# A change to a kernel

A Trainium2 kernel in raw Bass for eight cores. Each change is traced through the code before it is run; then its result is given, and at the end why.

## The inputs

From the reference program:

~~~python
kernel_name = 'mk_prb_d1_jaxref_1024_94cc3e'
def setup_inputs(seed: int = 0):
    np.random.seed(seed)
    _w = jnp.asarray
    def _L0_attn_setup():
        import jax, jax.numpy as jnp
        import numpy as np
        D_MODEL = 1024
        OMEGA_DIM = 64
        VQ_CODES = 256
        VQ_DIM = 64
        N_PARAMS = OMEGA_DIM * (OMEGA_DIM - 1) // 2
        TRIU_R, TRIU_C = np.triu_indices(OMEGA_DIM, k=1)
        RMS_EPS = 1e-06
        NORM_EPS = 1e-12
        def _normalize(v):
            n = jnp.linalg.norm(v, axis=-1, keepdims=True)
            return v / jnp.maximum(n, NORM_EPS)
        def _rmsnorm(x, w):
            ms = jnp.mean(x * x, axis=-1, keepdims=True)
            return x * jax.lax.rsqrt(ms + RMS_EPS) * w
        key = jax.random.key(seed)
        ks = jax.random.split(key, 12)
        B, L = (16, 4096)
        s = 0.02
        return {'x': jax.random.normal(ks[0], (B, L, D_MODEL), jnp.float32), 'omega_proj_w': jax.random.normal(ks[1], (N_PARAMS, D_MODEL), jnp.float32) * s, 'omega_proj_b': jnp.zeros((N_PARAMS,), jnp.float32), 'omega_out_w': jax.random.normal(ks[2], (D_MODEL, OMEGA_DIM), jnp.float32) * s, 'omega_out_b': jnp.zeros((D_MODEL,), jnp.float32), 'vq_proj_in_w': jax.random.normal(ks[3], (VQ_DIM, D_MODEL), jnp.float32) * s, 'vq_proj_in_b': jnp.zeros((VQ_DIM,), jnp.float32), 'vq_proj_out_w': jax.random.normal(ks[4], (D_MODEL, VQ_DIM), jnp.float32) * s, 'vq_proj_out_b': jnp.zeros((D_MODEL,), jnp.float32), 'codebook': jax.random.normal(ks[5], (VQ_CODES, VQ_DIM), jnp.float32), 'omega_mix': jnp.float32(0.1), 'vq_mix': jnp.float32(0.05), 'norm_w': jnp.ones((D_MODEL,), jnp.float32)}
    _L0_attn_in = _L0_attn_setup()
    def _L0_ffn_setup():
        import jax, jax.numpy as jnp
        import numpy as np
        def _binarize(w):
            alpha = jax.lax.stop_gradient(jnp.mean(jnp.abs(w), axis=1, keepdims=True))
            bw = alpha * jnp.sign(w)
            return w + jax.lax.stop_gradient(bw - w)
        key = jax.random.key(seed)
        k1, k2, k3, k4, k5 = jax.random.split(key, 5)
        D, H = (1024, 4096)
        x = jax.random.normal(k1, (64, 196, D), dtype=jnp.float32)
        w1 = jax.random.normal(k2, (H, D), dtype=jnp.float32) * 0.02
        b1 = jax.random.normal(k3, (H,), dtype=jnp.float32) * 0.02
        w2 = jax.random.normal(k4, (D, H), dtype=jnp.float32) * 0.02
        b2 = jax.random.normal(k5, (D,), dtype=jnp.float32) * 0.02
        return {'x': x, 'w1': w1, 'b1': b1, 'w2': w2, 'b2': b2}
    _L0_ffn_in = _L0_ffn_setup()
    _d = {
        "L0_attn_x": _L0_attn_in["x"],
        "L0_attn_omega_proj_w": _L0_attn_in["omega_proj_w"],
        "L0_attn_omega_proj_b": _L0_attn_in["omega_proj_b"],
        "L0_attn_omega_out_w": _L0_attn_in["omega_out_w"],
        "L0_attn_omega_out_b": _L0_attn_in["omega_out_b"],
        "L0_attn_vq_proj_in_w": _L0_attn_in["vq_proj_in_w"],
        "L0_attn_vq_proj_in_b": _L0_attn_in["vq_proj_in_b"],
        "L0_attn_vq_proj_out_w": _L0_attn_in["vq_proj_out_w"],
        "L0_attn_vq_proj_out_b": _L0_attn_in["vq_proj_out_b"],
        "L0_attn_codebook": _L0_attn_in["codebook"],
        "L0_attn_omega_mix": _L0_attn_in["omega_mix"],
        "L0_attn_vq_mix": _L0_attn_in["vq_mix"],
        "L0_attn_norm_w": _L0_attn_in["norm_w"],
        "L0_ffn_w1": _L0_ffn_in["w1"],
        "L0_ffn_b1": _L0_ffn_in["b1"],
        "L0_ffn_w2": _L0_ffn_in["w2"],
        "L0_ffn_b2": _L0_ffn_in["b2"],
    }
    _x0 = _d["L0_attn_x"]
    _d["L0_attn_x"] = jax.random.normal(jax.random.fold_in(jax.random.key(seed), 1), (16, 4096, 1024), dtype=_x0.dtype)
    del _x0
    return _d
~~~

## The kernel

This version passes the check below. Parts that the changes do not touch are left out, as marked.

~~~python
import dataclasses
import numpy as np
import concourse.bass as bass
import concourse.mybir as mybir
from concourse.bass_utils import run_bass_kernel_spmd
from contextlib import ExitStack
F32 = mybir.dt.float32
BF16 = mybir.dt.bfloat16
FP8 = mybir.dt.float8e4
ALU = mybir.AluOpType
AF = mybir.ActivationFunctionType
AX = mybir.AxisListType
B, L, D, H = 16, 4096, 1024, 4096
NCORE = 8
NB = B // NCORE
TCORE = NB * L
NGRP = TCORE // 128
NTILE = TCORE // 512
OD, VQN, VQD = 64, 256, 64
LN_EPS = 1e-5
RMS_EPS = 1e-6
NDEF = 4
LAG = 6
NOP = 35
PREP_O = {1: (8, 16), 2: (28, 32), 3: (32, 40), 4: (43, 51), 5: (54, 62)}
PREP_H = {2: (16, 28), 4: (40, 43), 5: (51, 54), 6: (62, 64)}
MEAN_AT = {2: 5, 6: 1}
TTR_O = {(2, 6): (0, 3), (2, 7): (3, 6), (3, 0): (30, 33),
         (6, 2): (0, 3), (6, 3): (3, 6), (6, 4): (6, 9), (6, 5): (9, 12), (6, 6): (12, 15), (6, 7): (15, 18)}
TTR_H = {3: (6, 30), 7: (18, 33)}
CHAIN_AT = {3: 1, 7: 0}
TR_AT = {3: (0,), 4: (1,), 5: (2,), 6: (3,)}
ALPHA_G = ((0, 2), (2, 4), (4, 6), (6, 8), (8, 10), (10, 12), (12, 16), (16, 20), (20, 24), (24, 28), (28, 32))
ALPHA_AT = {1: 0, 2: 1, 5: 2, 7: 3, 8: 4, 9: 5, 11: 6, 14: 7, 17: 8, 19: 9, 22: 10}
XN_AT = {0: 0, 5: 1, 14: 2, 21: 3}
SQ_AT = {8: 0, 15: 1, 22: 2, 29: 3}
LIE_AT = {3: 0, 10: 1, 17: 2, 24: 3}
def bc(ap, parts, free):
    return dataclasses.replace(ap, ap=[[0, parts]] + list(free))
def ramp_h1():
    order = []
    for i in range(32 + LAG):
        if i < 32:
            order.append((0, i))
        if i >= LAG:
            order.append((1, i - LAG))
    return order
RAMP = ramp_h1()
def z_order():
    order = []
    for t in range(NDEF, NTILE):
        order += [(t, j) for j in range(4)]
        if 9 <= t < 9 + NDEF:
            order += [(t - 9, j) for j in range(4)]
    return order
ZN = {tj: n for n, tj in enumerate(z_order())}
def rc(g):
    return 8 * (g // 4) + g % 4
def nmc(g):
    return rc(g) + 4
def h1_seq(t, m):
    if t < 2:
        return RAMP.index((t, m))
    return 32 * t + m
def signs_by(i):
    if i < LAG:
        return i + 4
    if i < 32:
        return LAG + 4 + (8 * (i - LAG)) // 5
    return signs_by(31) + (3 * (i - 31)) // 5
def group_of(i):
    return [a <= i < b for a, b in ALPHA_G].index(True)
def o2_bank(o):
    if o < 6:
        return (3, 4, 5, 6, 7, 2)[o]
    return 3 + o % 2
def build_program():
    nc = bass.Bass("TRN2", target_bir_lowering=False)
    def din(name, shape):
        return nc.dram_tensor(name, shape, F32, kind="ExternalInput").ap()
    x_h = din("x", [TCORE, D])
    out_h = nc.dram_tensor("out", [TCORE, D], F32, kind="ExternalOutput").ap()
    w1_h = din("w1t", [32, 128, D])
    w2_h = din("w2t", [32, 128, D])
    b1_h = din("b1c", [128, 32])
    b2_h = din("b2", [1, D])
    gam_h = din("gam", [1, D])
    opw_h = din("opwz", [32, 96, D])
    opb_h = din("opbz", [96, 32])
    vqw_h = din("vqw", [VQD, D])
    vqb_h = din("vqb", [VQD, 1])
    stack_h = din("owstack", [128, D])
    rows_h = din("obrows", [2, D])
    cbT_h = din("cbT", [VQD, VQN])
    cbz_h = din("cbz", [128, 2 * 128])
    mix_h = din("mix", [1, 2])
    eye_h = din("eyef", [128, 128])
    rev_h = din("rev", [1, VQN])
    ctx = ExitStack()
    def sb(name, shape, dtp):
        return ctx.enter_context(nc.sbuf_tensor(name, shape, dtp))
# ... lines 102 to 114 left out
    eyef = sb("eyef_s", [128, 128], F32)
    ones128 = sb("ones128", [128, 128], F32)
    eyeb = sb("eyeb", [128, 128], BF16)
    alpha1 = sb("alpha1", [128, 32], F32)
    b1c = sb("b1c_s", [128, 32], F32)
    konst = sb("konst", [128, 5], F32)
# ... lines 121 to 132 left out
    P = sb("P", [96, 32], F32)
# ... lines 134 to 142 left out
    U = sb("U", [64, 64], F32)
# ... lines 144 to 146 left out
    def over(base, name, shape, dtp, off):
        return nc.alloc_sbuf_tensor_at(name, shape, dtp, offset=nc.lookup_mloc(base).addr + off)
# ... lines 149 to 162 left out
    b2_rep = over(wreg, "b2_rep", [128, D], F32, 12288)
    wab = over(wreg, "wab", [128, 8 * 128], F32, 12288)
    KB = [ctx.enter_context(nc.psum_tensor(f"K{i}", [128, 512], F32)) for i in range(8)]
    def sem(name):
        return ctx.enter_context(nc.semaphore(name))
# ... lines 168 to 179 left out
    st_d = [sem(f"st_d{i}") for i in range(3)]
    pe_tr = sem("pe_tr"); dve_tr = sem("dve_tr"); act_tr = sem("act_tr"); act_eye = sem("act_eye")
    pe_h1 = sem("pe_h1"); pe_o2 = sem("pe_o2"); pe_al = sem("pe_al"); pe_a2 = sem("pe_a2")
    pe_lie = sem("pe_lie"); pe_g1 = sem("pe_g1"); pe_ch = sem("pe_ch"); pe_fin = sem("pe_fin")
    act_sgn = sem("act_sgn"); act_gelu = sem("act_gelu"); act_xh = sem("act_xh")
    act_xn = sem("act_xn"); act_sq = sem("act_sq"); act_xnb = sem("act_xnb")
    dve_init = sem("dve_init"); dve_red = sem("dve_red"); dve_al = sem("dve_al"); dve_mv = sem("dve_mv")
    dve_acc = sem("dve_acc"); dve_ev = sem("dve_ev")
    dve_y = sem("dve_y"); dve_pre = sem("dve_pre"); dve_z = sem("dve_z"); dve_hs = sem("dve_hs")
# ... lines 189 to 191 left out
    def xn_of(t):
        return xn_b if t == 1 else xn_a
    def g_of(t):
        return g1 if t == 1 else g0
    def xh_of(t):
        s = t if t < NDEF else NDEF
        return xh[:, 512 * s: 512 * (s + 1)]
    def ystage(t, j):
        if t < 2:
            return wslot(j)
        return zbuf[:, D * j: D * (j + 1)]
    def xslot(t, j):
        if t < NDEF:
            e = (4 * t + j) % 3
            return pring[:, D * e: D * (e + 1)]
        return zbuf[:, D * j: D * (j + 1)]
    def wslot(i):
        r = (0, 1, 4, 5)[i % 4]
        return wreg[:, D * r: D * (r + 1)]
    def w1slot(i):
        e = i % 8
        if e < 4:
            return wslot(e)
        if e < 6:
            return w1x[:, D * (e - 4): D * (e - 3)]
        return xbr[:, D * (e - 6): D * (e - 5)]
    def op_ring(e):
        return wslot(e)
    def pslot(g):
        if g == 3:
            return x0last[:, :]
        if 4 <= g < 8:
            return x1buf[:, D * (g - 4): D * (g - 3)]
        return pring[:, D * (g % 3): D * (g % 3 + 1)]
    def trbank(t, j, hf):
        n = 2 * j + hf
        return KB[(3, 4, 5, 0, 1, 2, 6, 7)[n]] if t == 0 else KB[3 + n % 3]
    def tr_by_act(t, j):
        return j == 2 if t == 0 else j % 2 == 1
    def tr_count(t, j, act):
        return sum(2 for tt in range(2) for jj in range(4) if (tt, jj) <= (t, j) and tr_by_act(tt, jj) == act)
    def rowbuf(t, j):
        if t < 2 and j >= 2:
            return xnb_x[:, D * (j - 2): D * (j - 1)]
        return xnb[:, D * (j % 2): D * (j % 2 + 1)]
    def p_landed(g):
        if 3 <= g < 8:
            return ld_q[g - 3], 16
        return ld_p[g % 3], 16 if g < 3 else 16 * ((g - 8) // 3 + 2)
    def sync_prog(sy):
        def prep_load(g):
            if 8 <= g < 11:
                sy.wait_ge(dve_acc, 8)
            elif g >= 11:
                sy.wait_ge(dve_acc, g - 2)
            sy.dma_start(out=pslot(g), in_=x_h[128 * g: 128 * (g + 1), :]).then_inc(p_landed(g)[0], 16)
        issued = {"x": 8}
        def prep_upto(last):
            for g in range(issued["x"], min(last + 1, NGRP)):
                prep_load(g)
            issued["x"] = max(issued["x"], last + 1)
        def xb_load(t, j):
            if 4 * t + j >= 10:
                sy.wait_ge(act_xnb, 4 * t + j - 1)
            else:
                sy.wait_ge(act_sgn, 32)
                sy.wait_ge(dve_red, 32)
            sy.dma_start(out=xbr[:, D * (j % 2): D * (j % 2 + 1)],
                         in_=x_h[512 * t + 128 * j: 512 * t + 128 * (j + 1), :]).then_inc(ld_xb[j % 2], 16)
        def w_load(i):
            if i < 32:
                if i >= 8:
                    sy.wait_ge(act_sgn, i - 7)
                    sy.wait_ge(dve_red, i - 7)
                sy.dma_start(out=w1slot(i), in_=w1_h[i, :, :]).then_inc(ld_w1[i % 8], 16)
            else:
                n = i - 7 if i < 36 else i - 3
                sy.wait_ge(act_sgn, n)
                sy.wait_ge(dve_red, n)
                sy.dma_start(out=wslot(i), in_=w2_h[i - 32, :, :]).then_inc(ld_w[i % 4], 16)
        def z_load(t, j):
            sy.wait_ge(st[j], 16 * t)
            sy.dma_start(out=zbuf[:, D * j: D * (j + 1)],
                         in_=x_h[512 * t + 128 * j: 512 * t + 128 * (j + 1), :]).then_inc(ld_z[j], 16)
        def turn(t, j):
            sy.wait_ge(act_xnb, 4 * t + j + 1)
            sy.wait_ge(pe_h1, 32 * t)
            sy.dma_start_transpose(out=xn_of(t)[:].rearrange("p (c q) -> p c q", c=8)[:, :, 128 * j: 128 * (j + 1)],
                                   in_=rowbuf(t, j)).then_inc(ld_tr[j], 16)
        def def_load(d, j):
            e = 4 * d + j
            if e >= 3:
                sy.wait_ge(st_d[e % 3], 16 * (e // 3))
            else:
                sy.wait_ge(dve_acc, NGRP)
            sy.dma_start(out=xslot(d, j),
                         in_=x_h[512 * d + 128 * j: 512 * d + 128 * (j + 1), :]).then_inc(ld_d[e % 3], 16)
        def op_load(b, i):
# ... lines 290 to 292 left out
            elif (e - 4) % NOP < 33:
                sy.wait_ge(dve_ttr, 33 * ((e - 4) // NOP) + (e - 4) % NOP + 1)
            else:
                sy.wait_ge(pe_fin, (e - 4) // NOP + 1)
            slot = op_ring(e)
# ... lines 298 to 301 left out
            elif i == 33:
                sy.dma_start(out=slot, in_=stack_h[:, :]).then_inc(ld_op[e % 4], 16)
            else:
                sy.dma_start(out=slot[0:2, :], in_=rows_h[:, :]).then_inc(ld_op[e % 4], 16)
        for g in range(4):
# ... lines 307 to 317 left out
        for t in range(1, NTILE):
# ... lines 319 to 323 left out
            if t in PREP_H:
                for g in range(*PREP_H[t]):
                    prep_upto(g + 3 if t == 2 else g + 2)
            if t >= NDEF:
                z_load(t, 3)
# ... lines 329 to 346 left out
            for u in range(8):
                if t in PREP_O and u < PREP_O[t][1] - PREP_O[t][0]:
                    prep_upto(PREP_O[t][0] + u + (3 if t == 1 else 2))
                if t >= 2 and t < NTILE - 1 and u == 0:
                    turn(t + 1, 2)
# ... lines 352 to 364 left out
    def gpsimd_prog(g):
        def rs(gg):
            c = gg % 4
            g.wait_ge(dve_mv, gg + 1)
            g.tensor_tensor(ve[:, c: c + 1], mv[:, 2 * c + 1: 2 * c + 2], konst[:, 0:1], ALU.add)
            g.tensor_tensor(ve[:, 4 + c: 5 + c], mv[:, 2 * c: 2 * c + 1], konst[:, 4:5], ALU.mult)
            g.drain()
            g.tensor_tensor(stt[:, rc(gg): rc(gg) + 1], ve[:, c: c + 1], konst[:, 1:2], ALU.pow)
            g.drain()
            g.tensor_tensor(stt[:, nmc(gg): nmc(gg) + 1], ve[:, 4 + c: 5 + c], stt[:, rc(gg): rc(gg) + 1],
                            ALU.mult).then_inc(pool_rs, 1)
        def r2(n):
            c = n % 4
            g.wait_ge(act_sq, n + 1)
            g.tensor_tensor(ve2[:, c: c + 1], ms[:, c: c + 1], konst[:, 2:3], ALU.add)
            g.drain()
            g.tensor_tensor(rstd2[:, c: c + 1], ve2[:, c: c + 1], konst[:, 1:2], ALU.pow).then_inc(pool_r2, 1)
        def store(t, j):
            if t < NDEF:
                g.wait_ge(dve_ev, 8 * t + 2 * j + 2)
            else:
                g.wait_ge(dve_y, 8 * (t - NDEF) + 2 * j + 2)
            g.dma_start(out=out_h[512 * t + 128 * j: 512 * t + 128 * (j + 1), :],
                        in_=ystage(t, j)).then_inc(st[j], 16)
        def store_def(d, j):
            e = 4 * d + j
            g.wait_ge(dve_z, ZN[(d, j)] + 1)
            g.wait_ge(st[j], 16 * (d + 1))
            g.dma_start(out=out_h[512 * d + 128 * j: 512 * d + 128 * (j + 1), :],
                        in_=xslot(d, j), accum_op=ALU.add).then_inc(st_d[e % 3], 16)
# ... lines 395 to 412 left out
        for t in range(1, NTILE):
# ... lines 414 to 431 left out
            for u in range(8):
                if t == 1 and u == 0:
                    store(0, 3)
                if u in (2, 4, 6):
                    store(t, u // 2 - 1)
                if t in CHAIN_AT and u == CHAIN_AT[t]:
                    g.wait_ge(dve_ch, 5 * (t // 4) + 1)
                    g.tensor_tensor(vqs[:, :], vqs[:, :], konst[0:1, 3:4], ALU.pow).then_inc(pool_vq, 1)
                if t in PREP_O and u < PREP_O[t][1] - PREP_O[t][0]:
                    rs(PREP_O[t][0] + u)
                if 9 <= t < 9 + NDEF and u in (2, 4, 6):
                    r2(ZN[(t - 9, u // 2 - 1)])
                    store_def(t - 9, u // 2 - 1)
        t = NTILE - 1
        for hf in range(2):
            g.wait_ge(dve_y, 8 * (t - NDEF) + 7 + hf)
            g.dma_start(out=out_h[512 * t + 384: 512 * t + 512, 512 * hf: 512 * hf + 512],
                        in_=ystage(t, 3)[:, 512 * hf: 512 * hf + 512]).then_inc(st[3], 16)
        for j in range(3):
            g.wait_ge(st[j], 16 * NTILE)
        g.wait_ge(st[3], 16 * NTILE + 16)
        for e in range(3):
            g.wait_ge(st_d[e], 16 * len(range(e, 4 * NDEF, 3)))
    def bc_cols(tl, col, n):
        a = tl[:, col: col + 1]
        return dataclasses.replace(a, ap=[list(a.ap[0]), [0, n]])
    def tensor_prog(t_):
        s1v = s1T[:].rearrange("p (m h c) -> p m h c", h=128, c=8)
        def tr(t, j):
            t_.wait_ge(act_xnb, 4 * t + j + 1)
            b = rowbuf(t, j)
            for hf in range(2):
                n = 2 * j + hf
                if t == 1 and n >= 3:
                    jj = (n - 3) // 2
                    if tr_by_act(1, jj):
                        t_.wait_ge(act_tr, tr_count(1, jj, True) - 1 + (n - 3) % 2)
                    else:
                        t_.wait_ge(dve_tr, tr_count(1, jj, False) - 1 + (n - 3) % 2)
                bank = trbank(t, j, hf)
                for c in range(4):
                    mm = t_.matmul(bank[:, 128 * c: 128 * (c + 1)], b[:, 512 * hf + 128 * c: 512 * hf + 128 * (c + 1)],
                                   eyeb[:, :], start=True, stop=True)
                mm.then_inc(pe_tr, 1)
        def h1(t, m):
            q = h1_seq(t, m)
            if q >= 3:
                t_.wait_ge(act_gelu, q - 2)
            if t == 0:
                t_.wait_ge(act_sgn, m + 1)
            bank = KB[q % 3]
            src = xn_of(t)
            if m == 0 and t < 2:
                t_.wait_ge(dve_tr, tr_count(t, 3, False))
                t_.wait_ge(act_tr, tr_count(t, 3, True))
            if m == 0 and t >= 2:
                for j in range(4):
                    t_.wait_ge(ld_tr[j], 16 * (t - 1))
            for c in range(8):
                mm = t_.matmul(bank[:, :], s1v[:, m, :, c],
                               src[:, 512 * c: 512 * (c + 1)], start=(c == 0), stop=(c == 7))
            mm.then_inc(pe_h1, 1)
        def o2_unit(t, u):
            o = 8 * t + u
            j, hf = u // 2, u % 2
            gsrc = g_of(t)
            if o < 8:
                t_.wait_ge(dve_ev, o - 5)
            else:
                t_.wait_ge(dve_ev, o - 1)
            bank = KB[o2_bank(o)]
            for k in range(32):
                if u == 0:
                    t_.wait_ge(act_gelu, h1_seq(t, k) + 1)
                mm = t_.matmul(bank[:, :], gsrc[:, 512 * k + 128 * j: 512 * k + 128 * (j + 1)],
                               s2T[:, D * k + 512 * hf: D * k + 512 * (hf + 1)],
                               start=(k == 0), stop=(k == 31))
            mm.then_inc(pe_o2, 1)
        def lie(t, j):
            n = ZN[(t, j)]
            if n >= 1:
                t_.wait_ge(dve_pre, n)
            if t == 7 and j == 0:
                t_.wait_ge(dve_hm, 2)
            t_.wait_ge(act_xh, t + 1)
            t_.wait_ge(dve_mb, t // 8 + 1)
            w = xh_of(t)[0:65, 128 * j: 128 * (j + 1)]
            M = Mb[t // 8]
            t_.matmul(KB[5][:, :], w, M[0:65, 0:512], start=True, stop=True)
            t_.matmul(KB[6][:, :], w, M[0:65, 512:1024], start=True, stop=True).then_inc(pe_lie, 1)
        def mean_rows(b):
            t_.wait_ge(dve_hs, b + 1)
            if b == 1:
                t_.wait_ge(dve_pre, ZN[(6, 3)] + 1)
            t_.matmul(KB[5][:, :], ones128[:, :], acc[:, 0:512], start=True, stop=True)
            t_.matmul(KB[6][:, :], ones128[:, :], acc[:, 512:1024], start=True, stop=True).then_inc(pe_g1, 1)
        def chain(b, step):
            mb = KB[7]
            if step == 0:
                t_.wait_ge(dve_par, b + 1)
                if b == 0:
                    t_.wait_ge(ld_late, 32)
                t_.matmul(mb[0:64, 0:32], eyef[0:96, 64:128], P[0:96, :], start=True, stop=True)
                for v in range(2):
                    t_.matmul(mb[0:128, 64 + v: 65 + v], cbT[0:64, 128 * v: 128 * (v + 1)], vqc[0:64, 0:1],
                              start=True, stop=True)
                t_.matmul(mb[0:1, 66:67], vqc[0:64, 0:1], vqc[0:64, 0:1],
                          start=True, stop=True).then_inc(pe_ch, 1)
            if step == 1:
                t_.wait_ge(dve_ch, 5 * b + 2)
                t_.matmul(mb[0:64, 128:192], U[0:64, 0:64], eyef[0:64, 0:64], start=True, stop=True)
                t_.matmul(mb[0:1, 256:384], sc_c[:, 0:1], eyef[:, :], start=True, stop=True)
                t_.matmul(mb[0:1, 384:512], sc_c[:, 1:2], eyef[:, :],
                          start=True, stop=True).then_inc(pe_ch, 1)
            if step == 2:
                t_.wait_ge(dve_ch, 5 * b + 3)
                t_.matmul(mb[0:64, 192:256], omg[0:64, 0:64], omg[0:64, 0:64], start=True, stop=True)
                t_.matmul(mb[0:128, 68:69], rowS[0:1, 0:128], ones128[0:1, 0:1], start=True, stop=True)
                t_.matmul(mb[0:128, 69:70], rowS[0:1, 128:256], ones128[0:1, 0:1],
                          start=True, stop=True).then_inc(pe_ch, 1)
            if step == 3:
                t_.wait_ge(dve_ch, 5 * b + 4)
                t_.matmul(mb[0:64, 0:64], om2[0:64, 0:64], omg[0:64, 0:64], start=True, stop=True)
                t_.matmul(mb[0:128, 72:73], cbz[:, 0:128], ohc[:, 0:1], start=True, stop=False)
                t_.matmul(mb[0:128, 72:73], cbz[:, 128:256], ohc[:, 1:2],
                          start=False, stop=True).then_inc(pe_ch, 1)
            if step == 4:
                t_.wait_ge(dve_ch, 5 * b + 5)
                for i in (33, 34):
                    e = NOP * b + i
                    t_.wait_ge(ld_op[e % 4], 16 * (e // 4 + 1))
                if b == 1:
                    t_.wait_ge(dve_pre, ZN[(7, 3)] + 1)
                sk = op_ring(NOP * b + 33)
                rw = op_ring(NOP * b + 34)
                for hf in range(2):
                    s = slice(512 * hf, 512 * hf + 512)
                    t_.matmul(KB[5 + hf][0:65, :], km1[:, 0:65], sk[:, s], start=True, stop=False)
                    mm = t_.matmul(KB[5 + hf][0:65, :], km2[0:2, 0:65], rw[0:2, s], start=False, stop=True)
                mm.then_inc(pe_fin, 1)
        t_.wait_ge(dve_init, 2)
        t_.wait_ge(act_eye, 1)
        for j in range(4):
            tr(0, j)
        for i in range(32 + LAG):
            for j in TR_AT.get(i, ()):
                tr(1, j)
            if i < 32:
                h1(0, i)
            if i in ALPHA_AT:
                q = ALPHA_AT[i]
                a, b = ALPHA_G[q]
                t_.wait_ge(dve_red, b)
                if q >= 2:
                    t_.wait_ge(dve_al, q - 1)
                for w in range(a, b):
                    e = w % 8
                    mm = t_.matmul(KB[6 + q % 2][:, w - a: w - a + 1], wab[:, 128 * e: 128 * (e + 1)], ones128[:, 0:1],
                                   start=True, stop=True)
                mm.then_inc(pe_al, 1)
            if i >= LAG:
                h1(1, i - LAG)
        t_.wait_ge(dve_al, len(ALPHA_G))
        for k in range(32):
            t_.wait_ge(act_sgn, 33 + k)
            for o in range(5):
                j, hf = o // 2, o % 2
                mm = t_.matmul(KB[o2_bank(o)][:, :], g0[:, 512 * k + 128 * j: 512 * k + 128 * (j + 1)],
                               s2T[:, D * k + 512 * hf: D * k + 512 * (hf + 1)],
                               start=(k == 0), stop=(k == 31))
                if k == 31:
                    mm.then_inc(pe_o2, 1)
        t_.wait_ge(act_gelu, 64)
        for k in range(32):
            if k == 16:
                t_.wait_ge(dve_red, 64)
                t_.matmul(KB[0][:, :], ones128[:, :], wreg[:, 2048:2560], start=True, stop=True)
                t_.matmul(KB[1][:, :], ones128[:, :], wreg[:, 2560:3072], start=True, stop=True).then_inc(pe_a2, 1)
            mm = t_.matmul(KB[2][:, :], g0[:, 512 * k + 256: 512 * k + 384],
                           s2T[:, D * k + 512: D * k + 1024], start=(k == 0), stop=(k == 31))
        mm.then_inc(pe_o2, 1)
        o2_unit(0, 6)
        o2_unit(0, 7)
        for u in range(8):
            o2_unit(1, u)
        for t in range(2, NTILE):
            for m in range(32):
                if t == 2 and m < 3:
                    t_.wait_ge(dve_ev, 6)
                h1(t, m)
                if t >= NDEF and m in LIE_AT:
                    lie(t, LIE_AT[m])
            for u in range(8):
                if t in MEAN_AT and u == MEAN_AT[t]:
                    mean_rows(t // 4)
                if t in CHAIN_AT and 0 <= u - CHAIN_AT[t] < 5:
                    chain(t // 4, u - CHAIN_AT[t])
                if 9 <= t < 9 + NDEF and u % 2 == 1:
                    lie(t - 9, u // 2)
                o2_unit(t, u)
    def vector_prog(v):
        done = {"acc": 0}
        def stats(g):
            x = pslot(g)
            s = st6[:, 12 * (g % 2): 12 * (g % 2 + 1)]
            c = g % 4
            v.wait_ge(*p_landed(g))
            v.bn_stats(s[:, 0:6], x[:, 0:512])
            v.bn_stats(s[:, 6:12], x[:, 512:1024])
            v.drain()
            if g >= 4:
                v.wait_ge(pool_rs, g - 3)
            v.bn_aggr(mv[:, 2 * c: 2 * c + 2], s).then_inc(dve_mv, 1)
        def accum(g):
            v.wait_ge(pool_rs, g + 1)
            if g % 32 == 0:
                v.tensor_scalar(acc[:], pslot(g), stt[:, rc(g): rc(g) + 1], None, ALU.mult).then_inc(dve_acc, 1)
            else:
                v.scalar_tensor_tensor(acc[:], pslot(g), stt[:, rc(g): rc(g) + 1], acc[:],
                                       ALU.mult, ALU.add).then_inc(dve_acc, 1)
            v.drain()
        def accum_to(last):
            for g in range(done["acc"], last + 1):
                accum(g)
            done["acc"] = last + 1
        def prep(g):
            stats(g)
            accum_to(g - 1)
        def red(i):
            v.wait_ge(ld_w1[i % 8], 16 * (i // 8 + 1))
            if i >= 8:
                v.wait_ge(pe_al, group_of(i - 8) + 1)
            v.tensor_reduce(wab[:, 128 * (i % 8): 128 * (i % 8 + 1)],
                            w1slot(i).rearrange("p (h c) -> p h c", c=8),
                            axis=AX.X, op=ALU.add, apply_absolute_value=True).then_inc(dve_red, 1)
        def alpha(q):
            a, b = ALPHA_G[q]
            v.wait_ge(pe_al, q + 1)
            v.tensor_scalar(alpha1[:, a: b], KB[6 + q % 2][:, 0: b - a], 1.0 / D, None,
                            ALU.mult).then_inc(dve_al, 1)
        def copy_tr(t, j):
            for hf in range(2):
                v.wait_ge(pe_tr, 8 * t + 2 * j + hf + 1)
                v.tensor_copy(xn_of(t)[:].rearrange("p (c q) -> p c q", c=8)[:, 4 * hf: 4 * hf + 4, 128 * j: 128 * (j + 1)],
                              trbank(t, j, hf)[:, :].rearrange("p (c q) -> p c q", c=4)).then_inc(dve_tr, 1)
        def w2abs(kp):
            i = 32 + 2 * kp
            v.wait_ge(ld_w[i % 4], 16 * ((i - 32) // 4 + 1))
            v.wait_ge(ld_w[i % 4 + 1], 16 * ((i - 32) // 4 + 1))
            if kp == 0:
                lo, n, dst = 0, 2, 3
            elif kp % 2 == 0:
                lo, n, dst = 0, 3, 3
            else:
                lo, n, dst = 3, 3, 2
            v.tensor_reduce(wreg[:, D * dst: D * (dst + 1)],
                            wreg[:, D * lo: D * (lo + n)].rearrange("p (r d) -> p d r", r=n),
                            axis=AX.X, op=ALU.add, apply_absolute_value=True).then_inc(dve_red, 2)
            v.drain()
        def ev(o):
            t, u = o // 8, o % 8
            j, hf = u // 2, u % 2
            v.wait_ge(pe_o2, o + 1)
            s = slice(512 * hf, 512 * hf + 512)
            if t < NDEF:
                if t in (1, 3) and hf == 0:
                    v.wait_ge(st[j], 16 * t)
                dst = ystage(t, j)[:, s]
            else:
                dst = tmp[:, 512 * (o % 2): 512 * (o % 2 + 1)]
            v.scalar_tensor_tensor(dst, KB[o2_bank(o)][:, :], 1.0, alpha2[:, s],
                                   ALU.mult, ALU.mult).then_inc(dve_ev, 1)
        def add_z(o):
            t, u = o // 8, o % 8
            j, hf = u // 2, u % 2
            if t >= NDEF:
                zz = zbuf[:, D * j + 512 * hf: D * j + 512 * hf + 512]
                v.tensor_tensor(zz, zz, tmp[:, 512 * (o % 2): 512 * (o % 2 + 1)], ALU.add).then_inc(dve_y, 1)
        def pre(n):
            v.wait_ge(act_xn, n + 1)
            v.wait_ge(pe_lie, n + 1)
            b = D * (n % 2)
            v.tensor_tensor(preb[:, b: b + 512], preb[:, b: b + 512], KB[5][:, :], ALU.add)
            v.tensor_tensor(preb[:, b + 512: b + D], preb[:, b + 512: b + D], KB[6][:, :],
                            ALU.add).then_inc(dve_pre, 1)
        def fin(t, j):
            n = ZN[(t, j)]
            pb = preb[:, D * (n % 2): D * (n % 2 + 1)]
            xs = xslot(t, j)
            v.wait_ge(pool_r2, n + 1)
            if n == 0:
                v.wait_ge(ld_gb, 32)
            v.scalar_tensor_tensor(pb, pb, rstd2[:, n % 4: n % 4 + 1], gamma_rep[:], ALU.mult, ALU.mult)
            v.drain()
            v.tensor_tensor(xs, xs, pb, ALU.add)
            v.drain()
            v.tensor_tensor(xs, xs, b2_rep[:], ALU.add).then_inc(dve_z, 1)
        def hsum(b):
            v.tensor_reduce(nmrs[:, :], stt[:, 64 * b: 64 * (b + 1)].rearrange(
                "p (t a j) -> p t a j", a=2, j=4)[:, :, 1, :], axis=AX.XY, op=ALU.add)
            v.drain()
            v.tensor_scalar(acc[:], acc[:], nmrs[:, 0:1], None, ALU.add).then_inc(dve_hs, 1)
        def hm(b):
            v.wait_ge(pe_g1, b + 1)
            v.tensor_scalar(acc[:, 0:512], KB[5][:, :], 1.0 / L, None, ALU.mult)
            v.tensor_scalar(acc[:, 512:1024], KB[6][:, :], 1.0 / L, None, ALU.mult).then_inc(dve_hm, 1)
            v.drain()
        def ttr(b, i):
            e = NOP * b + i
            r = op_ring(e)
            v.wait_ge(ld_op[e % 4], 16 * (e // 4 + 1))
            n = 96 if i < 32 else 64
            dst = P[:, i: i + 1] if i < 32 else vqc[:, 0:1]
            v.scalar_tensor_tensor(r[0:n, :], r[0:n, :], 1.0, acc[0:n, :], ALU.mult, ALU.mult,
                                   accum_out=dst).then_inc(dve_ttr, 1)
        def params(b):
            v.drain()
            if b == 0:
                v.wait_ge(ld_small, 96)
            v.tensor_tensor(P[:, :], P[:, :], opb_s[:, :], ALU.add)
            v.tensor_tensor(vqc[:, :], vqc[:, :], vqb_s[:, :], ALU.add).then_inc(dve_par, 1)
        def cb_norm():
            v.wait_ge(ld_small, 96)
            for u in range(2):
                cc = v.scalar_tensor_tensor(tmp[:, 0:64], cbz[:, 128 * u + 64: 128 * u + 128], 1.0,
                                            cbz[:, 128 * u + 64: 128 * u + 128],
                                            ALU.mult, ALU.mult, accum_out=cbn[:, u: u + 1])
                v.drain()
            cc.then_inc(dve_cbn, 1)
        def cb_norm_inv():
            v.wait_ge(pool_cbn, 1)
            v.tensor_scalar_max(cbn[:, :], cbn[:, :], 1e-12)
            v.drain()
            v.reciprocal(cbn[:, :], cbn[:, :])
            v.drain()
        def chain(b, step):
            mb = KB[7]
            if step < 4:
                v.wait_ge(pe_ch, 4 * b + step + 1)
# ... lines 771 to 775 left out
            if step == 1:
# ... lines 777 to 782 left out
                v.drain()
                v.tensor_scalar(rowS[:, :], mb[0:1, 256:512], vqn[:, 0:1], None, ALU.mult)
                v.drain()
                v.reduce_max(mx[:, :], rowS[:, :], axis=AX.X)
# ... lines 787 to 790 left out
                v.drain()
                v.tensor_scalar(rowS[:, :], rev[:, :], mx[:, 0:1], None, ALU.is_equal).then_inc(dve_ch, 1)
            if step == 2:
                v.tensor_copy(om2[:, :], mb[0:64, 192:256])
                v.scalar_tensor_tensor(gt[:, :], mb[0:64, 192:256], -0.5, gt[:, :], ALU.mult, ALU.add)
                v.tensor_copy(ohc[:, :], mb[:, 68:70]).then_inc(dve_ch, 1)
            if step == 3:
                v.drain()
                v.scalar_tensor_tensor(gt[:, :], mb[0:64, 0:64], 1.0 / 6.0, gt[:, :], ALU.mult, ALU.add)
                v.drain()
                v.tensor_scalar(km1[0:64, 0:64], gt[:, :], mixr[0:64, 0:1], None, ALU.mult)
                v.tensor_scalar(km1[64:128, 64:65], mb[64:128, 72:73], mixr[64:128, 1:2], None,
                                ALU.mult).then_inc(dve_ch, 1)
            if step == 4:
                v.wait_ge(pe_fin, b + 1)
                v.tensor_copy(Mb[b][0:65, 0:512], KB[5][0:65, :])
                v.tensor_copy(Mb[b][0:65, 512:1024], KB[6][0:65, :]).then_inc(dve_mb, 1)
        v.memset(konst[:, 0:1], LN_EPS)
        v.memset(konst[:, 1:2], -0.5)
        v.memset(konst[:, 2:3], RMS_EPS)
        v.memset(konst[:, 4:5], -1.0)
        v.drain()
        v.memset(konst[:, 3:4], 0.5).then_inc(dve_init, 1)
        v.memset(ones128[:], 1.0)
        v.memset(km1[:], 0.0)
        v.memset(km2[:], 0.0)
        v.memset(xh[64:65, :], 1.0)
        v.drain()
        v.memset(nmrs[:], 0.0).then_inc(dve_init, 1)
        for g in range(4):
            stats(g)
        copy_tr(0, 0)
        copy_tr(0, 1)
        copy_tr(0, 3)
        red(0)
        red(1)
        stats(4)
        stats(5)
        alpha(0)
        red(2)
        red(3)
        stats(6)
        stats(7)
        alpha(1)
        red(4)
        red(5)
        copy_tr(1, 0)
        red(6)
        alpha(2)
        red(7)
        copy_tr(1, 2)
        red(8)
        red(9)
        alpha(3)
        accum(0)
        red(10)
        red(11)
        alpha(4)
        accum(1)
        for q in range(6, 11):
            for i in range(*ALPHA_G[q]):
                red(i)
            alpha(q - 1)
            if q < 9:
                accum(2 * q - 10)
                accum(2 * q - 9)
        done["acc"] = 8
        alpha(10)
        v.drain()
        for kp in range(16):
            w2abs(kp)
        v.wait_ge(pe_a2, 1)
        v.tensor_scalar(alpha2[:, 0:512], KB[0][:, :], 1.0 / H, None, ALU.mult)
        v.tensor_scalar(alpha2[:, 512:1024], KB[1][:, :], 1.0 / H, None, ALU.mult)
        v.drain()
        for o in range(7):
            ev(o)
        for t in range(1, NTILE):
            if t >= 2:
                ev(8 * t - 1)
                v.drain()
                add_z(8 * t - 1)
                if 9 <= t - 1 < 9 + NDEF:
                    fin(t - 10, 3)
            if t == 2:
                for g in range(*PREP_H[2]):
                    prep(g)
            if t == 3:
                cb_norm()
                for i in range(*TTR_H[3]):
                    ttr(0, i)
                cb_norm_inv()
            if t >= NDEF:
                for j in range(4):
                    if t in PREP_H and j < PREP_H[t][1] - PREP_H[t][0]:
# ... lines 886 to 898 left out
            for u in range(8):
# ... lines 900 to 910 left out
                if t == 3 and u == 0:
                    params(0)
                if t in CHAIN_AT and 0 <= u - CHAIN_AT[t] < 5:
                    chain(t // 4, u - CHAIN_AT[t])
                if t in PREP_O and u < PREP_O[t][1] - PREP_O[t][0]:
                    prep(PREP_O[t][0] + u)
# ... lines 917 to 928 left out
    def scalar_prog(s):
        def sgn(i):
            if i < 32:
                s.wait_ge(ld_w1[i % 8], 16 * (i // 8 + 1))
            else:
                s.wait_ge(ld_w[i % 4], 16 * ((i - 32) // 4 + 1))
            dst = s1T[:, D * i: D * (i + 1)] if i < 32 else s2T[:, D * (i - 32): D * (i - 31)]
            src = w1slot(i) if i < 32 else wslot(i)
            if i == 40:
                s.wait_ge(dve_acc, 8)
            s.activation(dst, src, AF.Sign, saturate=False).then_inc(act_sgn, 1)
        def gelu(t, m):
            q = h1_seq(t, m)
            s.wait_ge(pe_h1, q + 1)
            if t == 0 and m in [a for a, b in ALPHA_G]:
                s.wait_ge(dve_al, group_of(m) + 1)
            if t == 1 and m == 24:
                s.wait_ge(dve_red, 32)
            if t == 0 and m == 0:
                s.wait_ge(ld_b1, 16)
            s.activation(g_of(t)[:, 512 * m: 512 * (m + 1)], KB[q % 3][:, :], AF.Gelu,
                         bias=b1c[:, m: m + 1], scale=alpha1[:, m: m + 1]).then_inc(act_gelu, 1)
        def rows(t, j):
            n = 4 * t + j
            if t < 2:
                src = pslot(n)
            else:
                src = xbr[:, D * (j % 2): D * (j % 2 + 1)]
                s.wait_ge(ld_xb[j % 2], 16 * (2 * (t - 2) + j // 2 + 1))
            s.wait_ge(pool_rs, n + 1)
            if t == 1:
                s.wait_ge(pe_tr, 2 * j + 2)
            if n in (8, 9):
                s.wait_ge(pe_tr, 2 * (n - 4) + 2)
            if n >= 10:
                s.wait_ge(ld_tr[(n - 2) % 4], 16 * ((n - 2) // 4 - 1))
            s.activation(rowbuf(t, j), src, AF.Identity, bias=stt[:, nmc(n): nmc(n) + 1],
                         scale=stt[:, rc(n): rc(n) + 1]).then_inc(act_xnb, 1)
        def copy_tr(t, j):
            for hf in range(2):
                s.wait_ge(pe_tr, 8 * t + 2 * j + hf + 1)
                s.activation(xn_of(t)[:].rearrange("p (c q) -> p c q", c=8)[:, 4 * hf: 4 * hf + 4, 128 * j: 128 * (j + 1)],
                             trbank(t, j, hf)[:, :].rearrange("p (c q) -> p c q", c=4),
                             AF.Identity).then_inc(act_tr, 1)
        def head(t):
            if t < 2:
                s.wait_ge(dve_tr, tr_count(t, 3, False))
                s.wait_ge(act_tr, tr_count(t, 3, True))
            else:
                for j in range(4):
                    s.wait_ge(ld_tr[j], 16 * (t - 1))
            if t > NDEF:
                s.wait_ge(pe_lie, ZN[(t - 1, 3)] + 1)
            s.activation(xh_of(t)[0:64, :], xn_of(t)[0:64, 0:512], AF.Identity).then_inc(act_xh, 1)
        def xn(t, j):
            n = ZN[(t, j)]
            gg = 4 * t + j
            if t < NDEF:
                e = 4 * t + j
                s.wait_ge(ld_d[e % 3], 16 * (e // 3 + 1))
            else:
                s.wait_ge(ld_z[j], 16 * (t - NDEF + 1))
                s.wait_ge(pool_rs, gg + 1)
            if n >= 2:
                s.wait_ge(dve_z, n - 1)
            s.activation(preb[:, D * (n % 2): D * (n % 2 + 1)], xslot(t, j), AF.Identity,
                         bias=stt[:, nmc(gg): nmc(gg) + 1],
                         scale=stt[:, rc(gg): rc(gg) + 1]).then_inc(act_xn, 1)
        def sq(t, j):
            n = ZN[(t, j)]
            s.wait_ge(dve_pre, n + 1)
            if n >= 4:
                s.wait_ge(pool_r2, n - 3)
            s.drain()
            s.activation(junk[:, :], preb[:, D * (n % 2): D * (n % 2 + 1)], AF.Square, scale=1.0 / 32.0,
                         accum_out=ms[:, n % 4: n % 4 + 1]).then_inc(act_sq, 1)
        s.wait_ge(dve_init, 1)
        s.activation(ms[:, 0:1], konst[:, 0:1], AF.Square)
        s.wait_ge(ld_eye, 16)
        s.activation(eyeb[:], eyef[:], AF.Identity).then_inc(act_eye, 1)
        rows(0, 0)
        sgn(0)
        for j in range(1, 4):
            rows(0, j)
        copy_tr(0, 2)
        for i in range(1, 4):
            sgn(i)
        rows(1, 0)
        for i in range(32 + LAG):
            for w in range(signs_by(i - 1) if i else 4, signs_by(i)):
                sgn(w)
            if i < 32:
                gelu(0, i)
            if i < 3:
                rows(1, i + 1)
            if i in (3, 5):
                copy_tr(1, i - 2)
            if i == 7:
                head(0)
            if i >= LAG:
                gelu(1, i - LAG)
            if i == LAG + 1:
                head(1)
        for w in range(signs_by(31 + LAG), 64):
            sgn(w)
        for j in range(4):
            rows(2, j)
        for t in range(2, NTILE):
            head(t)
            for m in range(32):
                if t >= NDEF and m in XN_AT:
                    xn(t, XN_AT[m])
                gelu(t, m)
                if t >= NDEF and m in SQ_AT:
                    sq(t, SQ_AT[m])
            if t < NTILE - 1:
                rows(t + 1, 0)
                rows(t + 1, 1)
            if 9 <= t < 9 + NDEF:
                xn(t - 9, 0)
                xn(t - 9, 1)
            if t < NTILE - 1:
                rows(t + 1, 2)
                rows(t + 1, 3)
            if 9 <= t < 9 + NDEF:
                d = t - 9
                sq(d, 0)
                xn(d, 2)
                sq(d, 1)
                xn(d, 3)
# ... lines 1059 to 1062 left out
        def _(eng):
            tensor_prog(eng)
        @block.vector
        def _(eng):
            vector_prog(eng)
        @block.scalar
        def _(eng):
            scalar_prog(eng)
        @block.sync
        def _(eng):
            sync_prog(eng)
        @block.gpsimd
        def _(eng):
            gpsimd_prog(eng)
    return nc, ctx
def _lay_upper(rows, width):
    r, c = np.triu_indices(OD, k=1)
    full = np.zeros((OD, OD, width), dtype=np.float32)
    full[r, c] = rows.reshape(OD * (OD - 1) // 2, width)
    outp = np.zeros((32, 96, width), dtype=np.float32)
    outp[:, 0:64] = full[:, 32:64].transpose(1, 0, 2)
    outp[:, 64:96] = full[0:32, 0:32].transpose(1, 0, 2)
    return outp
def kernel(**inputs):
    def f32(key):
        return np.ascontiguousarray(np.asarray(inputs[key], dtype=np.float32))
# ... lines 1089 to 1123 left out
~~~

## The check

Each version is built for the chip and then run in the instruction-level simulator with its race detector on. The run must end, and the outputs must be finite and agree with the reference within bounds. A version can fail by a data race, a semaphore race, a deadlock, NaN or inf, wrong values, a read of memory that it has not written, or a refusal by the build. The simulator fills memory that was never written with NaN and refuses most reads of bytes that still belong to an earlier tile. The race detector takes semaphore waits and drains, with what follows from them, as order. Queue order serves between TensorE's matmuls and transposes, except in the row-tile case below; on another engine it does not order a compute instruction's write after an earlier compute instruction's read, whatever the distance. It also counts as data races, when nothing orders them, two engines on one PSUM bank and 32-partition quadrant, reads included; two matmuls from different row tiles of one tiling mode into one bank and quadrant; and two Pool instructions in which different Q7 cores both read or both write the same 16 partitions, the cores being counted from each operand's start partition. A wait on an engine's compute instruction covers its earlier compute instructions. Most reads of SBUF or PSUM bytes last written under another tensor's name are refused, padding included.

## Change 1, to the kernel above

~~~diff
--- before.py
+++ after.py
@@ -20,7 +20,7 @@
 LN_EPS = 1e-5
 RMS_EPS = 1e-6
 NDEF = 4
-LAG = 6
+LAG = 7
 NOP = 35
 PREP_O = {1: (8, 16), 2: (28, 32), 3: (32, 40), 4: (43, 51), 5: (54, 62)}
 PREP_H = {2: (16, 28), 4: (40, 43), 5: (51, 54), 6: (62, 64)}
@@ -28,10 +28,10 @@
 TTR_O = {(2, 6): (0, 3), (2, 7): (3, 6), (3, 0): (30, 33),
          (6, 2): (0, 3), (6, 3): (3, 6), (6, 4): (6, 9), (6, 5): (9, 12), (6, 6): (12, 15), (6, 7): (15, 18)}
 TTR_H = {3: (6, 30), 7: (18, 33)}
-CHAIN_AT = {3: 1, 7: 0}
-TR_AT = {3: (0,), 4: (1,), 5: (2,), 6: (3,)}
+CHAIN_AT = {3: 1, 7: 1}
+TR_AT = {4: (0,), 5: (1,), 6: (2,), 7: (3,)}
 ALPHA_G = ((0, 2), (2, 4), (4, 6), (6, 8), (8, 10), (10, 12), (12, 16), (16, 20), (20, 24), (24, 28), (28, 32))
-ALPHA_AT = {1: 0, 2: 1, 5: 2, 7: 3, 8: 4, 9: 5, 11: 6, 14: 7, 17: 8, 19: 9, 22: 10}
+ALPHA_AT = {1: 0, 3: 1, 6: 2, 7: 3, 8: 4, 9: 5, 11: 6, 14: 7, 17: 8, 19: 9, 22: 10}
 XN_AT = {0: 0, 5: 1, 14: 2, 21: 3}
 SQ_AT = {8: 0, 15: 1, 22: 2, 29: 3}
 LIE_AT = {3: 0, 10: 1, 17: 2, 24: 3}
@@ -66,7 +66,7 @@
     if i < LAG:
         return i + 4
     if i < 32:
-        return LAG + 4 + (8 * (i - LAG)) // 5
+        return LAG + 3 + (8 * (i - LAG)) // 5
     return signs_by(31) + (3 * (i - 31)) // 5
 def group_of(i):
     return [a <= i < b for a, b in ALPHA_G].index(True)
@@ -225,7 +225,7 @@
         return pring[:, D * (g % 3): D * (g % 3 + 1)]
     def trbank(t, j, hf):
         n = 2 * j + hf
-        return KB[(3, 4, 5, 0, 1, 2, 6, 7)[n]] if t == 0 else KB[3 + n % 3]
+        return KB[(3, 4, 5, 0, 1, 2, 6, 7)[n]] if t == 0 else KB[(3, 4, 5, 7)[n % 4]]
     def tr_by_act(t, j):
         return j == 2 if t == 0 else j % 2 == 1
     def tr_count(t, j, act):
@@ -462,12 +462,11 @@
             b = rowbuf(t, j)
             for hf in range(2):
                 n = 2 * j + hf
-                if t == 1 and n >= 3:
-                    jj = (n - 3) // 2
-                    if tr_by_act(1, jj):
-                        t_.wait_ge(act_tr, tr_count(1, jj, True) - 1 + (n - 3) % 2)
+                if t == 1 and j >= 2:
+                    if tr_by_act(1, j - 2):
+                        t_.wait_ge(act_tr, tr_count(1, j - 2, True) - 1 + hf)
                     else:
-                        t_.wait_ge(dve_tr, tr_count(1, jj, False) - 1 + (n - 3) % 2)
+                        t_.wait_ge(dve_tr, tr_count(1, j - 2, False) - 1 + hf)
                 bank = trbank(t, j, hf)
                 for c in range(4):
                     mm = t_.matmul(bank[:, 128 * c: 128 * (c + 1)], b[:, 512 * hf + 128 * c: 512 * hf + 128 * (c + 1)],
@@ -582,11 +581,11 @@
                 q = ALPHA_AT[i]
                 a, b = ALPHA_G[q]
                 t_.wait_ge(dve_red, b)
-                if q >= 2:
-                    t_.wait_ge(dve_al, q - 1)
+                if q >= 1:
+                    t_.wait_ge(dve_al, q)
                 for w in range(a, b):
                     e = w % 8
-                    mm = t_.matmul(KB[6 + q % 2][:, w - a: w - a + 1], wab[:, 128 * e: 128 * (e + 1)], ones128[:, 0:1],
+                    mm = t_.matmul(KB[6][:, w - a: w - a + 1], wab[:, 128 * e: 128 * (e + 1)], ones128[:, 0:1],
                                    start=True, stop=True)
                 mm.then_inc(pe_al, 1)
             if i >= LAG:
@@ -667,7 +666,7 @@
         def alpha(q):
             a, b = ALPHA_G[q]
             v.wait_ge(pe_al, q + 1)
-            v.tensor_scalar(alpha1[:, a: b], KB[6 + q % 2][:, 0: b - a], 1.0 / D, None,
+            v.tensor_scalar(alpha1[:, a: b], KB[6][:, 0: b - a], 1.0 / D, None,
                             ALU.mult).then_inc(dve_al, 1)
         def copy_tr(t, j):
             for hf in range(2):
@@ -825,32 +824,35 @@
         red(0)
         red(1)
         stats(4)
+        alpha(0)
         stats(5)
-        alpha(0)
         red(2)
         red(3)
         stats(6)
+        alpha(1)
         stats(7)
-        alpha(1)
+        copy_tr(1, 0)
         red(4)
         red(5)
-        copy_tr(1, 0)
+        copy_tr(1, 2)
+        alpha(2)
         red(6)
-        alpha(2)
         red(7)
-        copy_tr(1, 2)
         red(8)
+        alpha(3)
         red(9)
-        alpha(3)
+        alpha(4)
         accum(0)
         red(10)
         red(11)
-        alpha(4)
         accum(1)
         for q in range(6, 11):
             for i in range(*ALPHA_G[q]):
                 red(i)
-            alpha(q - 1)
+                if i == 12:
+                    alpha(5)
+            if q > 6:
+                alpha(q - 1)
             if q < 9:
                 accum(2 * q - 10)
                 accum(2 * q - 9)
@@ -1013,17 +1015,16 @@
         copy_tr(0, 2)
         for i in range(1, 4):
             sgn(i)
-        rows(1, 0)
         for i in range(32 + LAG):
             for w in range(signs_by(i - 1) if i else 4, signs_by(i)):
                 sgn(w)
             if i < 32:
                 gelu(0, i)
-            if i < 3:
-                rows(1, i + 1)
-            if i in (3, 5):
-                copy_tr(1, i - 2)
-            if i == 7:
+            if i < 4:
+                rows(1, i)
+            if i in (4, 6):
+                copy_tr(1, i - 3)
+            if i == 8:
                 head(0)
             if i >= LAG:
                 gelu(1, i - LAG)
~~~

### Trace

**Step 1, the diff in order.**
- `LAG` goes 6 to 7: order of h1 and gelu for tiles 0 and 1, `h1_seq`, banks KB0–2.
- `CHAIN_AT[7]` goes 0 to 1: chain(1, ·) on TensorE, VectorE and Pool, bank KB7.
- `TR_AT` runs one trip later; `ALPHA_AT` moves q=1 to trip 3 and q=2 to trip 6.
- `signs_by` middle branch: `LAG + 3`, which is still 10.
- `trbank` for t=1 cycles KB3, KB4, KB5, KB7; the waits in `tr` change.
- alpha matmuls and reads all use KB6, with wait `dve_al >= q`.
- The vector ramp is reordered; alpha(5) moves after red(12).
- Scalar: rows(1,j) follow gelu(0,j); copy_tr(1,1) and (1,3) move to trips 4 and 6; head(0) to 8.

**Step 2, h1 numbering.** Indices: (0,6)=6, (0,7)=7, (1,0)=8, (0,8)=9, (1,1)=10, (0,31)=55, (1,24)=56, (1,31)=63. The scalar loop issues gelu(0,i), then gelu(1,i−7), the same order. Each h1 waits `act_gelu >= q - 2`, which covers the reader of bank q%3 three places back. Tile 2 starts at q=64, so the hand-over holds.

**Step 3, transpose banks.** For t=1, n=0..7 uses KB3,4,5,7,3,4,5,7. Does any bank still have a reader?
- Tile 0 had KB3, 4, 5, 7 read by VectorE. h1(0,0) waits dve_tr 6 and act_tr 2 on the same queue, ahead of tr(1,0), which covers all of them.
- j=2 (KB3, 4) waits dve_tr 8−1+hf = 7, 8, the two halves of (1,0).
- j=3 (KB5, 7) waits act_tr 4−1+hf = 3, 4, the two halves of (1,1).
- The first o2 pass writes KB3–7. Before it, h1(1,0) waited dve_tr 10 and act_tr 6, and `t_.wait_ge(dve_al, len(ALPHA_G))` covers KB6.

The Trainium skill's PSUM page makes two engines on one bank and quadrant an error, reads included; these waits keep the new KB7 use apart.

**Step 4, KB6 alone for alpha.** q=0 follows tile 0's n=6 in KB6, whose vector copy is within dve_tr 6. Each later q waits `dve_al >= q`, so alpha(q−1) has read KB6 before the next write. Vector increments: 0, 1, 2, 3, 4, then 5 in the loop at i==12, then 6 to 9 at q=7..10, then 10. That is eleven, in order, none twice, because `if q > 6` skips the old place.

**Step 5, can the stricter alpha chain lock up early?**
- Tensor trip 1: alpha 0 needs red 2; vector issues red0 and red1 before alpha(0).
- Trip 3: h1(0,3) needs gelu 1, which needs dve_al 1: given. Alpha 1 needs red 4 and dve_al 1; red2 and red3 come before alpha(1).
- Trip 4: tr(1,0) needs xnb 5: rows(1,0), after gelu(0,0), with stats(4) before alpha(0).
- rows(1,2) follows gelu(0,2), which needs dve_al 2; stats(6) is before alpha(1). rows(1,3) needs stats(7), right after alpha(1).
- Trip 6: tr(1,2) needs dve_tr 8, copy_tr(1,0), whose source is trip 4. Then alpha 2 needs red 6; red5 is before copy_tr(1,2) and alpha(2). copy_tr(1,2) itself waits for trip 6's tr, which needs neither.
- Trip 7: tr(1,3) needs act_tr 4 from scalar trip 4, after gelu(0,4), which needs dve_al 3 and thus trip 6. h1(0,7) needs gelu 5, the same one. Alpha 3 needs red 8; vector has red6, red7, red8 before alpha(3).
- h1(1,0) needs act_tr 6: copy_tr(1,3) follows gelu(0,6), which needs dve_al 4. Alpha 3's matmuls are earlier on the tensor queue, so no cycle.

**Step 6, the middle trips.** Trip 8: alpha 4 needs red 10, and red9 precedes alpha(4). Trip 9: alpha 5 needs red 12; red10 and red11 precede alpha(5). red(12) reuses wab slot 4 and waits pe_al 3, already reached. gelu(0,10) needs dve_al 6, gelu(0,12) dve_al 7. alpha(6) follows red19, whose load needs act_sgn 12; scalar trip 9 has reached 13. red18 and red19 need pe_al 6 from trip 9. Trip 11 needs red 16, all issued before alpha(6). Trips 14, 17, 19 need red 20, 24, 28, each before alpha(7), (8), (9). red31's load needs act_sgn 24, reached at scalar trip 16. This closes.

**Step 7, signs against loads.** signs_by: 6→10, 7→10, 8→11, 9→13, 14→21, 21→32, 22→34, 24→37, 31→48, 38→52. It never decreases. h1(0,i) needs i+1 signs; trip 8 has 11. Does sgn hit a load that waits on it? sgn(20) at trip 14 needs red 13, reached by red12. sgn(28) at trip 19 needs red 21, past alpha(6). sgn(36) at trip 24 needs n=33: w2abs(0) must have run, so alpha(10), tensor trip 22, which needs h1(0,22), q=37, gelu 35: (1,13) at scalar trip 20. w2abs(0) needs loads 32 and 33, with n at most 26. No cycle.

**Step 8, same-engine hazards.** st6 slots are reused across a drain in the stats between. wab slots keep their pe_al waits. rows(1,j) keeps its pe_tr 2j+2 wait. sgn(40) keeps `dve_acc, 8`, and accum(7) is issued in the q=8 pass. gelu(1,24) keeps dve_red 32. head(1), at trip 8, has act_tr 6 and dve_tr 10 behind h1(1,0). alpha1 columns are guarded by gelu(0,m)'s dve_al wait before the later gelu(1,m).

**Step 9, chain(1, ·) at u=1..5.** TensorE, VectorE and Pool all index by CHAIN_AT, so all move together, to the spacing used at t=3. Step 4's pe_fin product sits at u=5; vector's Mb[1] copy at u=5 raises dve_mb 2, before the head of t=8. lie(8,0) waits `dve_mb, t // 8 + 1` = 2, so KB5 and KB6 are free and Mb[1] is filled. o2 uses KB3 and KB4. Pool's pow at u=1 precedes store(7,0) at u=2. The positions of params(1) and the b=1 loads are in omitted lines; a later chain only relaxes the need for them.

**Step 10, weighing.** No fault was found. The riskiest new accesses are tile 1's transposes into KB7 and the single-bank alpha chain; the dve_tr 6 that h1(0,0) waits for, `act_tr, tr_count(1, j - 2, True) - 1 + hf` and `dve_al, q` close them. The residue is overlays and sync lines not printed. The forecast is a pass.

Verdict before the run: it passes the check (chance of passing: 90 in 100).

### Result

The version passed the check. It also gave the right result on a Trainium2 chip.

## Why change 1 passed

A near version failed with a data race:

~~~text
PsumBankConflict: PSUM bank conflict (core 0): PE WRITE(K6) and the earlier DVE READ(K6) both use PSUM bank 6, partitions 0-31, and nothing orders them: the earlier instruction is DVE instruction #82 and engine PE is only synchronized with DVE instructions through #81.
Prior Instruction I-10180 : DVE TensorScalarPtr out=[dt.float32@alpha1_set+16:[[32, 128], [1, 4]]] in=[dt.float32@K6_set+4:[[512, 128], [1, 4]], 0.0009765625] op0=AluOpType.mult reverse0=False op1=AluOpType.bypass reverse1=False apply_transpose=False is_tensor_scalar_addr=False is_scalar_tensor_tensor=False is_tensor_tensor_scan=False negate_second_output=False  update:S[dve_al]++1
[cut]
~~~

From that version to this one:

~~~diff
--- before.py
+++ after.py
@@ -582,9 +582,9 @@
                 a, b = ALPHA_G[q]
                 t_.wait_ge(dve_red, b)
-                if q >= 2:
-                    t_.wait_ge(dve_al, q - 1)
+                if q >= 1:
+                    t_.wait_ge(dve_al, q)
                 for w in range(a, b):
                     e = w % 8
-                    mm = t_.matmul(KB[6][:, 4 * (q % 2) + w - a: 4 * (q % 2) + w - a + 1], wab[:, 128 * e: 128 * (e + 1)], ones128[:, 0:1],
+                    mm = t_.matmul(KB[6][:, w - a: w - a + 1], wab[:, 128 * e: 128 * (e + 1)], ones128[:, 0:1],
                                    start=True, stop=True)
                 mm.then_inc(pe_al, 1)
@@ -667,5 +667,5 @@
             a, b = ALPHA_G[q]
             v.wait_ge(pe_al, q + 1)
-            v.tensor_scalar(alpha1[:, a: b], KB[6][:, 4 * (q % 2): 4 * (q % 2) + b - a], 1.0 / D, None,
+            v.tensor_scalar(alpha1[:, a: b], KB[6][:, 0: b - a], 1.0 / D, None,
                             ALU.mult).then_inc(dve_al, 1)
         def copy_tr(t, j):
~~~

The riskiest step is putting every alpha group in `KB[6]`. TensorE writes group q there while VectorE's alpha(q-1) may still be reading. `t_.wait_ge(dve_al, q)` keeps it right, since q increments mean alpha(0) to alpha(q-1) have finished.

The near version already used one bank, at column offset `4 * (q % 2)`, but waited only `q - 1`. Its message names a read of K6 at offset 4 into alpha1 at 16, four wide. That is alpha(7), group (16, 20). The write is group 8's at trip 17, the only later KB6 write whose waits on VectorE end at red(23). There `dve_red` 24 reaches red(23), the instruction before alpha(7) (#81 against #82), and `dve_al` 7 reaches alpha(6). h1(0,17) waits for 25 gelus, which ends at gelu(1,8), before gelu(0,16) and its `dve_al` 8.

Earlier groups were covered indirectly: groups 1 to 6 by a later red, group 7 through gelu(0,12). Groups 9 and 10 had the same gap (not run).

The deciding rule is the check's and the PSUM page's: a bank and quadrant conflict regardless of columns. The original kernel alternated KB6 and KB7, so `dve_al` q-1 sufficed. Tile 1's two transposes into KB7 are held by the `dve_tr` 6 that h1(0,0) waits for and by `act_tr` 4; `dve_tr` 7, 8 guard KB3 and KB4, and `act_tr` 3 guards KB5.

The trace in hindsight. The forecast was right. Step 4 decided it: each group waits for `dve_al` of q, so the previous read of KB6 is over; step 3 did the same for KB7. Recounted: the eleven alpha increments, `dve_tr` 7, 8 and 10, `act_tr` 3, 4 and 6, the signs_by values, q=37 and gelu 35 all agree with the code. Step 9 rested partly on left-out lines for params(1) and the second image's loads, and step 10 left overlays and sync lines open; the simulator's pass and the chip's right result settle those for this run. The near version confirms that the stricter wait was needed, not merely safe.

To carry over. When a PSUM double buffer is folded into one bank, check that each TensorE write waits for the immediately previous read, not the one before it; separate columns do not help, and indirect waits may cover only some of the groups.
